# A change to a kernel

A Trainium2 kernel in Tile for eight cores. Each change is traced through the code before it is run; then its result is given, and at the end why.

## The inputs

From the reference program:

~~~python
kernel_name = 'mk_adaln_d1_jaxref_r8_cb75fe'
~~~

The reference program's inputs, by name, type and shape, before any split over the cores:

~~~text
L0_attn_hidden_states: bfloat16 [16, 256, 128]
L0_attn_in_proj_w: bfloat16 [128, 512]
L0_attn_conv_w: bfloat16 [256, 4]
L0_attn_conv_b: bfloat16 [256]
L0_attn_x_proj_w: bfloat16 [256, 96]
L0_attn_dt_proj_w: bfloat16 [64, 256]
L0_attn_dt_proj_b: bfloat16 [256]
L0_attn_dt_ln_w: bfloat16 [64]
L0_attn_b_ln_w: bfloat16 [16]
L0_attn_c_ln_w: bfloat16 [16]
L0_attn_A_log: bfloat16 [256, 16]
L0_attn_D_skip: bfloat16 [256]
L0_attn_out_proj_w: bfloat16 [256, 128]
L0_attn_input_ln_w: bfloat16 [128]
L0_attn_pre_moe_ln_w: bfloat16 [128]
L0_attn_gate_w: bfloat16 [128, 512]
L0_attn_up_w: bfloat16 [128, 512]
L0_attn_down_w: bfloat16 [512, 128]
L0_ffn_w1s: bfloat16 [128, 512]
L0_ffn_w2s: bfloat16 [128, 512]
L0_ffn_w3s: bfloat16 [512, 128]
L0_ffn_W1: bfloat16 [8, 128, 512]
L0_ffn_W2: bfloat16 [8, 128, 512]
L0_ffn_W3: bfloat16 [8, 512, 128]
L0_ffn_Wg: bfloat16 [128, 8]
L0_c: bfloat16 [16, 128]
L0_wmod: bfloat16 [128, 768]
~~~

## The kernel

This version passes the check below.

~~~python
import concourse.bass as bass
import concourse.tile as tile
from concourse import mybir
F32 = mybir.dt.float32
F32R = mybir.dt.float32r
F16 = mybir.dt.float16
BF16 = mybir.dt.bfloat16
AF = mybir.ActivationFunctionType
ALU = mybir.AluOpType
NB = 2
T = 256
P = 128
NS = 16
BIG = 1.0e36
LEAD = 8
def input_shard_spec():
    ax = ("core_a", "core_b", "hbm")
    return {
        "L0_attn_hidden_states": (ax, None, None),
        "L0_c": (ax, None),
    }
def kernel(tc, ins, outs):
    nc = tc.nc
    with tc.sbuf_pool(name="const", bufs=1) as cp, \
            tc.sbuf_pool(name="work", bufs=2) as wp, \
            tc.sbuf_pool(name="scan", bufs=3) as sp, \
            tc.psum_pool(name="pm", bufs=2) as pm, \
            tc.psum_pool(name="pd", bufs=2) as pd, \
            tc.psum_pool(name="pb", bufs=2) as pb, \
            tc.psum_pool(name="pacc", bufs=1) as pacc:
        body(tc, nc, ins, outs, cp, wp, sp, pm, pd, pb, pacc)
def body(tc, nc, ins, outs, cp, wp, sp, pm, pd, pb, pacc):
    V, S, G, PE, SY = nc.vector, nc.scalar, nc.gpsimd, nc.tensor, nc.sync
    A = lambda n: ins["L0_attn_" + n]
    Fi = lambda n: ins["L0_ffn_" + n]
    out = outs[0]
    LNEXP = "natural_log_exp_and_others"
    def ctile(shape, dt, name):
        return cp.tile(shape, dt, name=name)
    def mm(shape=None, dt=F32):
        return pm.tile(shape or [P, 512], dt, tag="mm", name="mm")
    col = lambda a: a.rearrange("(p o) -> p o", o=1)
    x_tok = ctile([P, NB, 2 * P], BF16, "x_tok")
    win = ctile([P, 512], BF16, "win")
    vecs = ctile([P, 8], BF16, "vecs")
    cT = ctile([P, NB], BF16, "cT")
    wmod = wp.tile([P, 768], BF16, tag="zt", name="wmod", bufs=1)
    cw = ctile([P, 2, 4], BF16, "cw")
    alog = ctile([P, 2, NS], BF16, "alog")
    xpw = ctile([P, 2, 96], BF16, "xpw")
    dtw0 = ctile([64, 256], BF16, "dtw0")
    brow0 = ctile([1, 256], BF16, "brow0")
    wout0 = ctile([P, 2, P], BF16, "wout0")
    wg0 = ctile([P, 512], BF16, "wg0")
    wu0 = ctile([P, 512], BF16, "wu0")
    wd0 = ctile([P, 4, P], BF16, "wd0")
    wgate0 = ctile([P, 8], BF16, "wgate0")
    W1 = ctile([P, 9 * 512], BF16, "W1")
    W2 = ctile([P, 9 * 512], BF16, "W2")
    W3 = ctile([P, 9 * 512], BF16, "W3")
    V.memset(vecs[:], 0.0)
    SY.dma_start(out=x_tok[:], in_=A("hidden_states")[:, :, :].rearrange("b (p j) h -> p b (j h)", j=2))
    S.dma_start(out=cT[:], in_=ins["L0_c"][:, :].rearrange("b d -> d b"))
    S.preload_act_table_set(LNEXP)
    SY.dma_start(out=wmod[:], in_=ins["L0_wmod"][:, :])
    SY.dma_start(out=win[:], in_=A("in_proj_w")[:, :])
    SY.dma_start(out=cw[:], in_=A("conv_w")[:, :].rearrange("(c p) k -> p c k", p=P))
    SY.dma_start(out=vecs[:, 0:1], in_=col(A("input_ln_w")[:]))
    SY.dma_start(out=alog[:], in_=A("A_log")[:, :].rearrange("(c p) n -> p c n", p=P))
    SY.dma_start(out=vecs[:, 5:7], in_=A("conv_b")[:].rearrange("(c p) -> p c", p=P))
    SY.dma_start(out=xpw[:], in_=A("x_proj_w")[:, :].rearrange("(c p) m -> p c m", p=P))
    SY.dma_start(out=vecs[0:64, 4:5], in_=col(A("dt_ln_w")[:]))
    SY.dma_start(out=vecs[64:80, 4:5], in_=col(A("b_ln_w")[:]))
    SY.dma_start(out=vecs[96:112, 4:5], in_=col(A("c_ln_w")[:]))
    SY.dma_start(out=dtw0[:], in_=A("dt_proj_w")[:, :])
    SY.dma_start(out=brow0[:, :], in_=A("dt_proj_b")[:].rearrange("(o f) -> o f", o=1))
    SY.dma_start(out=vecs[:, 2:4], in_=A("D_skip")[:].rearrange("(c p) -> p c", p=P))
    SY.dma_start(out=wout0[:], in_=A("out_proj_w")[:, :].rearrange("(c p) m -> p c m", p=P))
    SY.dma_start(out=vecs[:, 1:2], in_=col(A("pre_moe_ln_w")[:]))
    SY.dma_start(out=wg0[:], in_=A("gate_w")[:, :])
    SY.dma_start(out=wu0[:], in_=A("up_w")[:, :])
    SY.dma_start(out=wd0[:], in_=A("down_w")[:, :].rearrange("(c p) m -> p c m", p=P))
    SY.dma_start(out=wgate0[:], in_=Fi("Wg")[:, :])
    SY.dma_start(out=W3[:, 4096:4608].rearrange("p (c m) -> p c m", c=4), in_=Fi("w3s")[:, :].rearrange("(c p) m -> p c m", p=P))
    SY.dma_start(out=W1[:, 4096:4608], in_=Fi("w1s")[:, :])
    SY.dma_start(out=W2[:, 4096:4608], in_=Fi("w2s")[:, :])
    SY.dma_start(out=W1[:, 0:4096].rearrange("p (e i) -> p e i", e=8), in_=Fi("W1")[:, :, :].rearrange("e h i -> h e i"))
    SY.dma_start(out=W2[:, 0:4096].rearrange("p (e i) -> p e i", e=8), in_=Fi("W2")[:, :, :].rearrange("e h i -> h e i"))
    SY.dma_start(out=W3[:, 0:4096].rearrange("p (e c m) -> p e c m", e=8, c=4),
                 in_=Fi("W3")[:, :, :].rearrange("e (c p) m -> p e c m", p=P))
    def diag(out_ap, in_ap, n):
        G.affine_select(out=out_ap, in_=in_ap, pattern=[[0, n], [-1, P]], compare_op=ALU.is_equal,
                        fill=0.0, base=0, channel_multiplier=1)
    def rsq(src, eps, name):
        l = wp.tile([P, T], F32, tag="rsl", name=name + "l")
        S.activation(out=l[:], in_=src, func=AF.Ln, bias=eps[:])
        r = wp.tile([P, T], F32, tag="rsr", name=name + "r")
        S.activation(out=r[:], in_=l[:], func=AF.Exp, scale=-0.5)
        return r
    recv = ctile([P, NB, 8, T], BF16, "recv")
    send = ctile([P, NB, T], BF16, "send")
    onesf = ctile([P, P], F32, "onesf")
    identb = ctile([P, P], BF16, "identb")
    cent32 = ctile([P, P], F32, "cent32")
    centb = ctile([P, P], BF16, "centb")
    epsln = ctile([P, 1], F32, "epsln")
    epsr = ctile([P, 1], F32, "epsr")
    meanr = ctile([P, P], F32R, "meanr")
    wmod32 = wp.tile([P, 768], F32, tag="PT", name="wmod32", bufs=1)
    identh = ctile([P, P], F16, "identh")
    onesr = ctile([P, T], F32R, "onesr")
    vec32 = ctile([P, 8], F32, "vec32")
    lnw, premoe, catw = vec32[:, 0:1], vec32[:, 1:2], vec32[:, 4:5]
    mod = ctile([P, 6, NB], F32, "mod")
    Wk = ctile([P, 4, 256], F32R, "Wk")
    Wz = ctile([P, 256], F32R, "Wz")
    xw = ctile([P, 2, P], F32R, "xw")
    blk = ctile([P, P], F32R, "blk")
    dtw = ctile([P, 256], F32R, "dtw")
    brow = ctile([P, 256], F32R, "brow")
    aneg = ctile([P, 2, NS], F32, "aneg")
    dA = ctile([P, 2 * NS, P], F32R, "dA")
    dD = ctile([P, 2, P], F32R, "dD")
    ones16 = ctile([P, P], F16, "ones16")
    sel = ctile([P, NS, P], F16, "sel")
    wout = ctile([P, 2, P], F32R, "wout")
    wg = ctile([P, 512], F32R, "wg")
    wu = ctile([P, 512], F32R, "wu")
    wd = ctile([P, 4, P], F32R, "wd")
    wgate = ctile([P, 8], F32, "wgate")
    identf = ctile([P, P], F32, "identf")
    tri = ctile([P, P], F16, "tri")
    iotaS = ctile([P, 768], F16, "iotaS")
    iota8 = ctile([P, 8], F32, "iota8")
    thr = ctile([P, 3], F32, "thr")
    ce = ctile([P, 8], F32, "ce")
    ones8 = ctile([P, 8], F32, "ones8")
    mhalf = ctile([P, 2], F32, "mhalf")
    sg = ctile([P, NB], F32, "sg")
    ec = ctile([P, NB], F32, "ec")
    sc = ctile([P, NB], F32, "sc")
    wgp = [ctile([P, 8], F32, "wgp%d" % b) for b in range(NB)]
    L0 = [ctile([P, 8], F32, "L0%d" % b) for b in range(NB)]
    hns = [ctile([P, T + 4], F32R, "hn%d" % b) for b in range(NB)]
    st = [dict() for _ in range(NB)]
    def setup_first():
        G.memset(onesf[:], 1.0)
        G.affine_select(out=identb[:], in_=onesf[:], pattern=[[-1, P]], compare_op=ALU.is_equal, fill=0.0,
                        base=0, channel_multiplier=1)
        V.memset(epsln[:], 1e-5)
        V.memset(epsr[:], 1e-6)
        V.memset(meanr[:].bitcast(F32), 1.0 / P)
        V.memset(ones16[:], 1.0)
        for b in range(NB):
            V.memset(hns[b][:, 0:4].bitcast(F32), 0.0)
        V.tensor_scalar(out=cent32[:], in0=identb[:], scalar1=-1.0 / P, scalar2=None, op0=ALU.add)
        V.tensor_copy(out=centb[:], in_=cent32[:])
        G.affine_select(out=sel[:], in_=ones16[:].unsqueeze(1).to_broadcast([P, NS, P]),
                        pattern=[[-1, NS], [0, P]], compare_op=ALU.is_equal, fill=0.0, base=-96,
                        channel_multiplier=1)
    def setup_mod():
        S.activation(out=ec[:], in_=cT[:], func=AF.Exp, scale=-1.0)
        S.activation(out=ec[:], in_=ec[:], func=AF.Ln, bias=1.0)
        S.activation(out=ec[:], in_=ec[:], func=AF.Exp, scale=-1.0)
        V.tensor_tensor(out=sc[:], in0=ec[:], in1=cT[:], op=ALU.mult)
        V.tensor_copy(out=wmod32[:, 0:256], in_=wmod[:, 0:256])
    def mod_part(ks):
        pmod = mm([P, len(ks), NB])
        for i, k in enumerate(ks):
            PE.matmul(pmod[:, i, :], lhsT=wmod32[:, k * P:(k + 1) * P], rhs=sc[:], start=True, stop=True)
        for i, k in enumerate(ks):
            if k in (1, 4):
                V.tensor_scalar(out=mod[:, k, :], in0=pmod[:, i, :], scalar1=1.0, scalar2=None, op0=ALU.add)
            else:
                V.tensor_copy(out=mod[:, k, :], in_=pmod[:, i, :])
    def setup_wk():
        V.tensor_copy(out=vec32[:, 0:1], in_=vecs[:, 0:1])
        for h in range(2):
            if h:
                yield
            pw = pd.tile([P, 2, 256], F32, tag="pd", name="pw")
            for kk in range(2):
                for c in range(2):
                    PE.matmul(pw[:, kk, c * P:(c + 1) * P],
                              lhsT=cw[:, c, h * 2 + kk:h * 2 + kk + 1].to_broadcast([P, P]),
                              rhs=identb[:], start=True, stop=True)
            for kk in range(2):
                V.scalar_tensor_tensor(out=Wk[:, h * 2 + kk, :], in0=pw[:, kk, :], scalar=lnw, in1=win[:, 0:256],
                                       op0=ALU.mult, op1=ALU.mult)
        V.tensor_scalar(out=Wz[:], in0=win[:, 256:512], scalar1=lnw, scalar2=None, op0=ALU.mult)
    def setup_an():
        S.activation(out=aneg[:], in_=alog[:], func=AF.Exp)
        V.tensor_scalar(out=aneg[:], in0=aneg[:], scalar1=-1.0, scalar2=None, op0=ALU.mult)
        an2 = aneg[:].rearrange("p c n -> p (c n)")
        for i in range(0, 32, 8):
            diag(dA[:, i:i + 8, :], an2[:, i:i + 8].unsqueeze(2).to_broadcast([P, 8, P]), 8)
    def setup_b():
        V.memset(xw[:].bitcast(F32), 0.0)
        V.memset(dtw[:].bitcast(F32), 0.0)
        V.memset(brow[:].bitcast(F32), 0.0)
        V.memset(onesr[:].bitcast(F32), 1.0)
        V.memset(blk[:].bitcast(F32), 0.0)
        V.memset(blk[0:64, 0:64].bitcast(F32), 1.0 / 64)
        V.memset(blk[64:80, 64:80].bitcast(F32), 1.0 / 16)
        V.memset(blk[96:112, 96:112].bitcast(F32), 1.0 / 16)
        V.tensor_copy(out=vec32[:, 5:7], in_=vecs[:, 5:7])
        V.tensor_copy(out=vec32[:, 4:5], in_=vecs[:, 4:5])
        V.tensor_copy(out=xw[:, :, 0:80], in_=xpw[:, :, 0:80])
        V.tensor_copy(out=xw[:, :, 96:112], in_=xpw[:, :, 80:96])
        V.tensor_copy(out=dtw[0:64, :], in_=dtw0[:])
        V.tensor_copy(out=brow[0:1, :], in_=brow0[:])
        V.tensor_copy(out=identh[:], in_=identb[:])
    def setup_late():
        V.tensor_copy(out=vec32[:, 1:4], in_=vecs[:, 1:4])
        diag(dD[:], vec32[:, 2:4].unsqueeze(2).to_broadcast([P, 2, P]), 2)
        V.tensor_copy(out=wout[:], in_=wout0[:])
        V.tensor_scalar(out=wg[:], in0=wg0[:], scalar1=premoe, scalar2=None, op0=ALU.mult)
        V.tensor_scalar(out=wu[:], in0=wu0[:], scalar1=premoe, scalar2=None, op0=ALU.mult)
        V.tensor_copy(out=wd[:], in_=wd0[:])
        V.tensor_copy(out=wgate[:], in_=wgate0[:])
        V.memset(ones8[:], 1.0)
        V.memset(mhalf[:], -0.5)
        yield
        mod_part((2, 3, 4, 5))
        yield
        for k in (2, 5):
            V.tensor_scalar(out=sg[:], in0=mod[:, k, :], scalar1=0.0, scalar2=2.0, op0=ALU.is_ge, op1=ALU.mult)
            V.scalar_tensor_tensor(out=mod[:, k, :], in0=mod[:, k, :], scalar=-1.0, in1=mod[:, k, :], op0=ALU.mult, op1=ALU.max)
            V.tensor_scalar(out=mod[:, k, :], in0=mod[:, k, :], scalar1=0.25, scalar2=None, op0=ALU.max)
            V.scalar_tensor_tensor(out=mod[:, k, :], in0=sg[:], scalar=-1.0, in1=mod[:, k, :], op0=ALU.add, op1=ALU.mult)
        yield
        gws = []
        for b in range(NB):
            gw = wp.tile([P, 8], F32, tag="gw", name="gw")
            V.tensor_scalar(out=gw[:], in0=wgate[:], scalar1=mod[:, 4, b:b + 1], scalar2=None, op0=ALU.mult)
            gws.append(gw)
        pw = mm([P, 2, 2, 8])
        for b in range(NB):
            PE.matmul(pw[:, b, 0, :], lhsT=cent32[:], rhs=gws[b][:], start=True, stop=True)
            PE.matmul(pw[:, b, 1, :], lhsT=mod[:, 3, b:b + 1].to_broadcast([P, P]), rhs=wgate[:], start=True, stop=True)
        yield
        for b in range(NB):
            V.tensor_copy(out=wgp[b][:], in_=pw[:, b, 0, :])
            V.tensor_copy(out=L0[b][:], in_=pw[:, b, 1, :])
        yield
    def setup_pool():
        G.affine_select(out=identf[:], in_=onesf[:], pattern=[[-1, P]], compare_op=ALU.is_equal, fill=0.0,
                        base=0, channel_multiplier=1)
        G.affine_select(out=tri[:], in_=ones16[:], pattern=[[1, P]], compare_op=ALU.is_gt, fill=0.0,
                        base=0, channel_multiplier=-1)
        G.iota(iotaS[:], pattern=[[1, 768]], base=0, channel_multiplier=0, allow_small_or_imprecise_dtypes=True)
        G.iota(iota8[:], pattern=[[1, 8]], base=0, channel_multiplier=0, allow_small_or_imprecise_dtypes=True)
        G.iota(thr[:], pattern=[[64, 3]], base=64, channel_multiplier=0, allow_small_or_imprecise_dtypes=True)
        G.iota(ce[:], pattern=[[-64, 8]], base=448, channel_multiplier=0, allow_small_or_imprecise_dtypes=True)
        G.tensor_copy(out=wmod32[:, 256:768], in_=wmod[:, 256:768])
    def pre_a(b):
        d = st[b]
        pt = mm([P, T])
        for j in range(2):
            PE.matmul(pt[:, j::2], lhsT=x_tok[:, b, j * P:(j + 1) * P], rhs=identb[:], start=True, stop=True)
        xT = ctile([P, T], BF16, "xT%d" % b)
        S.copy(out=xT[:], in_=pt[:])
        yield
        pxc = (pb if b else pacc).tile([P, T], F32, tag="pb" if b else "F0", name="pxc")
        PE.matmul(pxc[:], lhsT=centb[:], rhs=xT[:], start=True, stop=True)
        sq = wp.tile([P, T], F32R, tag="sq", name="sq")
        S.activation(out=sq[:], in_=pxc[:], func=AF.Square)
        yield
        pv = mm([P, T])
        PE.matmul(pv[:], lhsT=meanr[:], rhs=sq[:], start=True, stop=True)
        r = rsq(pv[:], epsln, "ln1")
        yield
        h0 = wp.tile([P, T], F32, tag="h0", name="h0")
        V.scalar_tensor_tensor(out=h0[:], in0=pxc[:], scalar=mod[:, 1, b:b + 1], in1=r[:], op0=ALU.mult, op1=ALU.mult)
        sq2 = wp.tile([P, T], F32R, tag="sq", name="sq2")
        S.activation(out=sq2[:], in_=h0[:], func=AF.Square, bias=mod[:, 0, b:b + 1])
        hT = ctile([P, T], F32, "hT%d" % b)
        G.tensor_scalar(out=hT[:], in0=h0[:], scalar1=mod[:, 0, b:b + 1], scalar2=None, op0=ALU.add)
        yield
        pv2 = mm([P, T])
        PE.matmul(pv2[:], lhsT=meanr[:], rhs=sq2[:], start=True, stop=True)
        r2 = rsq(pv2[:], epsr, "rms1")
        yield
        hn = hns[b]
        V.scalar_tensor_tensor(out=hn[:, 4:T + 4], in0=h0[:], scalar=mod[:, 0, b:b + 1], in1=r2[:], op0=ALU.add, op1=ALU.mult)
        d.update(xT=xT, hT=hT, hn=hn)
        yield
    def in_proj(b):
        d = st[b]
        pxs = pd.tile([P, 2, T], F32, tag="pd", name="pxs")
        for c in range(2):
            for k in range(4):
                PE.matmul(pxs[:, c, :], lhsT=Wk[:, k, c * P:(c + 1) * P], rhs=d["hn"][:, k + 1:k + 1 + T],
                          start=(k == 0), stop=(k == 3))
        d["pxs"] = pxs
    def x_silu(b):
        d = st[b]
        xs = ctile([P, 2, T], F32R, "xs%d" % b)
        for c in range(2):
            S.activation(out=xs[:, c, :], in_=d["pxs"][:, c, :], func=AF.Silu, bias=vec32[:, 5 + c:6 + c])
        d["xs"] = xs
    def z_proj(b):
        pz = pb.tile([P, 2, T], F32, tag="pb", name="pz")
        for c in range(2):
            PE.matmul(pz[:, c, :], lhsT=Wz[:, c * P:(c + 1) * P], rhs=st[b]["hn"][:, 4:T + 4], start=True, stop=True)
        st[b]["pz"] = pz
    def z_silu(b):
        zs = ctile([P, 2, T], F32, "zs%d" % b)
        S.activation(out=zs[:], in_=st[b]["pz"][:], func=AF.Silu)
        st[b]["zs"] = zs
    def x_proj(b):
        d = st[b]
        pp = pacc.tile([P, T], F32, tag="yp" if b else "F0", name="pp")
        for c in range(2):
            PE.matmul(pp[:], lhsT=xw[:, c, :], rhs=d["xs"][:, c, :], start=(c == 0), stop=(c == 1))
        sq3 = wp.tile([P, T], F32R, tag="sq", name="sq3")
        S.activation(out=sq3[:], in_=pp[:], func=AF.Square)
        d.update(pp=pp, sq3=sq3)
    def pre_c(b):
        d = st[b]
        xs, pp, sq3 = d["xs"], d["pp"], d["sq3"]
        pv3 = mm([P, T])
        PE.matmul(pv3[:], lhsT=blk[:], rhs=sq3[:], start=True, stop=True)
        r3 = rsq(pv3[:], epsr, "rms2")
        yield
        pn = wp.tile([P, T], F32R, tag="pn", name="pn", bufs=1)
        V.scalar_tensor_tensor(out=pn[:], in0=pp[:], scalar=catw, in1=r3[:], op0=ALU.mult, op1=ALU.mult)
        pnh = ctile([P, T], F16, "pnh%d" % b)
        V.tensor_copy(out=pnh[:], in_=pn[:])
        pdt = mm([P, 2, T])
        for c in range(2):
            PE.matmul(pdt[:, c, :], lhsT=dtw[:, c * P:(c + 1) * P], rhs=pn[:], start=True, stop=False)
            PE.matmul(pdt[:, c, :], lhsT=brow[:, c * P:(c + 1) * P], rhs=onesr[:], start=False, stop=True)
        pbt = pm.tile([P, 2, P], F16, tag="mm", name="pbt")
        for j in range(2):
            PE.transpose(pbt[:, j, :], pnh[:, j * P:(j + 1) * P], identh[:])
        sgd = wp.tile([P, 2, T], F32, tag="sgd", name="sgd", bufs=1)
        for c in range(2):
            S.activation(out=sgd[:, c, :], in_=pdt[:, c, :], func=AF.Abs)
            S.activation(out=sgd[:, c, :], in_=sgd[:, c, :], func=AF.Exp, scale=-1.0)
            S.activation(out=sgd[:, c, :], in_=sgd[:, c, :], func=AF.Ln, bias=1.0)
        yield
        BT = wp.tile([P, 2, NS], F16, tag="BT", name="BT")
        V.tensor_copy(out=BT[:], in_=pbt[:, :, 64:80])
        d["BT"], d["dB"] = BT, {}
        dt = ctile([P, 2, T], F32R, "dt%d" % b)
        u = wp.tile([P, 2, T], F16, tag="u", name="u", bufs=1)
        uT = ctile([P, 2, 2, P], F16, "uT%d" % b)
        d.update(dt=dt, uT=uT, pnh=pnh, a={}, Cb={})
        if b == 0:
            build_dB(b, 0)
            build_dB(b, 1)
        for c in range(2):
            V.scalar_tensor_tensor(out=dt[:, c, :], in0=pdt[:, c, :], scalar=0.0, in1=sgd[:, c, :], op0=ALU.max, op1=ALU.add)
            V.tensor_tensor(out=u[:, c, :], in0=dt[:, c, :], in1=xs[:, c, :], op=ALU.mult)
            V.memset(dt[:, c, 0:1].bitcast(F32), BIG)
            put = pm.tile([P, 2, P], F16, tag="mm", name="put")
            for j in range(2):
                PE.transpose(put[:, j, :], u[:, c, j * P:(j + 1) * P], identh[:])
            S.copy(out=uT[:, :, c, :], in_=put[:])
            yield
    def build_dB(b, i):
        d = st[b]
        q, j = divmod(i, 2)
        t = sp.tile([P, 4, P], F16, tag="dB", bufs=12, name="dB")
        diag(t[:], d["BT"][:, j, q * 4:(q + 1) * 4].unsqueeze(2).to_broadcast([P, 4, P]), 4)
        d["dB"][q, j] = t
    def front(b, u):
        d = st[b]
        c, q = divmod(u, 8)
        pa = pd.tile([P, 2, T], F32, tag="pd", name="pa")
        for i in range(2):
            PE.matmul(pa[:, i, :], lhsT=dA[:, c * NS + q * 2 + i, :], rhs=d["dt"][:, c, :], start=True, stop=True)
        a = sp.tile([P, 2 * T], F32, tag="a", bufs=LEAD + 2, name="a")
        S.activation(out=a[:], in_=pa[:].rearrange("p n t -> p (n t)"), func=AF.Exp)
        d["a"][u] = a
        if c == 0:
            pc = pd.tile([P, 2, T], F32, tag="pd", name="pc")
            for i in range(2):
                PE.matmul(pc[:, i, :], lhsT=sel[:, q * 2 + i, :], rhs=d["pnh"][:], start=True, stop=True)
            Cb = sp.tile([P, 2, T], F16, tag="Cb", bufs=10, name="Cb")
            S.copy(out=Cb[:], in_=pc[:])
            d["Cb"][q] = Cb
    def drive(b, u):
        d = st[b]
        c, q = divmod(u, 8)
        pbb = pb.tile([P, 2, T], F32, tag="pb", name="pbb")
        for j in range(2):
            PE.matmul(pbb[:, :, j * P:(j + 1) * P], lhsT=d["uT"][:, j, c, :],
                      rhs=d["dB"][q // 2, j][:, (q % 2) * 2:(q % 2) * 2 + 2, :], start=True, stop=True)
        d["pbb", u] = pbb
    def scan(b, u):
        d = st[b]
        q = u % 8
        hs = sp.tile([P, 2 * T], F16, tag="hs", bufs=4, name="hs")
        V.tensor_tensor_scan(out=hs[:], data0=d["a"][u][:], data1=d["pbb", u][:].rearrange("p n t -> p (n t)"), initial=0.0,
                             op0=ALU.mult, op1=ALU.add)
        hc = sp.tile([P, 2, T], F16, tag="hc", bufs=4, name="hc")
        eng = V if u == 15 and b == 1 else G
        eng.tensor_tensor(out=hc[:], in0=hs[:].rearrange("p (n t) -> p n t", n=2), in1=d["Cb"][q][:], op=ALU.mult)
        d["hc", u] = hc
    def collect(b, u):
        d = st[b]
        c, q = divmod(u, 8)
        if u == 0:
            d["yp"] = pacc.tile([P, 2, T], F32, tag="yp", name="yp")
            d["y2"] = ctile([P, 2, T], F32R, "y2%d" % b)
        yp, hc = d["yp"], d["hc", u]
        if q == 0:
            PE.matmul(yp[:, c, :], lhsT=dD[:, c, :], rhs=d["xs"][:, c, :], start=True, stop=False)
        for i in range(2):
            PE.matmul(yp[:, c, :], lhsT=identh[:], rhs=hc[:, i, :], start=False, stop=(q == 7 and i == 1))
    def gate(b, c):
        d = st[b]
        V.tensor_tensor(out=d["y2"][:, c, :], in0=d["yp"][:, c, :], in1=d["zs"][:, c, :], op=ALU.mult)
    def ff(b):
        d = st[b]
        F = pacc.tile([P, 512], F32, tag="yp" if b else "F0", name="F")
        fh = F[:, 0:T]
        ft = F[:, T:512].rearrange("p (j h) -> p j h", j=2)
        y2 = d["y2"]
        def acc(o, l, r, start=False, stop=False):
            PE.matmul(o, lhsT=l, rhs=r, start=start, stop=stop, skip_group_check=True)
        acc(fh, identf[:], d["hT"][:], start=True)
        for c in range(2):
            acc(fh, wout[:, c, :], y2[:, c, :])
        sq = wp.tile([P, T], F32R, tag="sq", name="sq")
        S.activation(out=sq[:], in_=fh, func=AF.Square)
        yield
        fpool, ftag = (pb, "pb") if b else (pm, "mm")
        def bank(shape):
            return fpool.tile(shape, F32, tag=ftag, name="fbank")
        pv = bank([P, T])
        PE.matmul(pv[:], lhsT=meanr[:], rhs=sq[:], start=True, stop=True)
        r = rsq(pv[:], epsr, "rms3")
        yield
        hn = wp.tile([P, T], F32R, tag="hn2", name="hn2", bufs=1)
        V.tensor_tensor(out=hn[:], in0=fh, in1=r[:], op=ALU.mult)
        act = wp.tile([P, 4, T], F32R, tag="act", name="act", bufs=1)
        def ffn(w):
            res = []
            for q in range(2):
                pg = bank([P, 2, T])
                for i in range(2):
                    k = q * 2 + i
                    PE.matmul(pg[:, i, :], lhsT=w[:, k * P:(k + 1) * P], rhs=hn[:], start=True, stop=True)
                res.append(pg)
            return res
        S.preload_act_table_set("silu_and_others")
        pgs = ffn(wg)
        sgs = []
        for q in range(2):
            sgg = wp.tile([P, 2, T], F32, tag="sgg", name="sgg")
            S.activation(out=sgg[:], in_=pgs[q][:], func=AF.Silu)
            sgs.append(sgg)
        S.preload_act_table_set("gelu_and_others" if b else LNEXP)
        if b == 0:
            yield
        pus = ffn(wu)
        yield
        for q in range(2):
            V.tensor_tensor(out=act[:, q * 2:q * 2 + 2, :], in0=pus[q][:], in1=sgs[q][:], op=ALU.mult)
            for k in (q * 2, q * 2 + 1):
                acc(fh, wd[:, k, :], act[:, k, :])
        yield
        x1 = wp.tile([P, T], F32, tag="x1", name="x1", bufs=1)
        V.scalar_tensor_tensor(out=x1[:], in0=fh, scalar=mod[:, 2, b:b + 1], in1=d["xT"][:], op0=ALU.mult, op1=ALU.add)
        pl = bank([P, 2, 8])
        for j in range(2):
            acc(ft[:, j, :], x1[:, j::2], identf[:])
        for j in range(2):
            PE.matmul(pl[:, j, :], lhsT=x1[:, j::2], rhs=wgp[b][:], start=True, stop=True)
        yield
        bs = wp.tile([P, 2, 6], F32, tag="bs", name="bs")
        ba = wp.tile([P, 2, 2], F32, tag="ba", name="ba")
        for j in range(2):
            V.bn_stats(out=bs[:, j, :], in_=ft[:, j, :])
        for j in range(2):
            V.bn_aggr(out=ba[:, j, :], in_=bs[:, j, :])
        ve = wp.tile([P, 2], F32, tag="ve", name="ve")
        V.tensor_scalar(out=ve[:], in0=ba[:, :, 1], scalar1=1e-5, scalar2=None, op0=ALU.add)
        r2 = wp.tile([P, 2], F32, tag="r2", name="r2")
        G.tensor_tensor(out=r2[:], in0=ve[:], in1=mhalf[:], op=ALU.pow)
        yield
        lg = wp.tile([P, 2, 8], F32, tag="lg", name="lg")
        mx = wp.tile([P, 2, 8], F32, tag="mx", name="mx")
        ix = wp.tile([P, 2, 8], mybir.dt.uint32, tag="ix", name="ix")
        xh = wp.tile([P, 2, P], F16, tag="xh", name="xh")
        for j in range(2):
            V.scalar_tensor_tensor(out=lg[:, j, :], in0=pl[:, j, :], scalar=r2[:, j:j + 1], in1=L0[b][:],
                                   op0=ALU.mult, op1=ALU.add)
        for j in range(2):
            V.max_with_indices(out_max=mx[:, j, :], out_indices=ix[:, j, :], in_=lg[:, j, :])
        ixf = wp.tile([P, 2, 1], F32, tag="ixf", name="ixf")
        V.tensor_copy(out=ixf[:], in_=ix[:, :, 0:1])
        V.tensor_scalar(out=xh[:, 0, :], in0=ft[:, 0, :], scalar1=ba[:, 0, 0:1], scalar2=r2[:, 0:1],
                        op0=ALU.subtract, op1=ALU.mult)
        oh = wp.tile([P, 2, 8], F16, tag="oh", name="oh")
        V.tensor_tensor(out=oh[:], in0=iota8[:].unsqueeze(1).to_broadcast([P, 2, 8]), in1=ixf[:].to_broadcast([P, 2, 8]),
                        op=ALU.is_equal)
        pr = bank([P, 3, 8])
        PE.matmul(pr[:, 2, :], lhsT=ones16[:], rhs=oh[:, 0, :], start=True, stop=False)
        PE.matmul(pr[:, 2, :], lhsT=ones16[:], rhs=oh[:, 1, :], start=False, stop=True)
        PE.matmul(pr[:, 0, :], lhsT=tri[:], rhs=oh[:, 0, :], start=True, stop=True)
        PE.matmul(pr[:, 1, :], lhsT=tri[:], rhs=oh[:, 1, :], start=True, stop=False)
        PE.matmul(pr[:, 1, :], lhsT=ones16[:], rhs=oh[:, 0, :], start=False, stop=True)
        V.tensor_scalar(out=xh[:, 1, :], in0=ft[:, 1, :], scalar1=ba[:, 1, 0:1], scalar2=r2[:, 1:2],
                        op0=ALU.subtract, op1=ALU.mult)
        d.update(xh=xh, acc=acc, ft=ft)
        yield
        gtt = wp.tile([P, 8, 3], F32, tag="gtt", name="gtt")
        V.tensor_tensor(out=gtt[:], in0=pr[:, 2, :].unsqueeze(2).to_broadcast([P, 8, 3]),
                        in1=thr[:].unsqueeze(1).to_broadcast([P, 8, 3]), op=ALU.is_gt)
        t1 = wp.tile([P, 2, 8], F32, tag="t1", name="t1")
        V.tensor_tensor(out=t1[:], in0=pr[:, 0:2, :], in1=oh[:], op=ALU.mult)
        nbk = wp.tile([P, 8, 1], F32, tag="nbk", name="nbk")
        V.tensor_reduce(out=nbk[:], in_=gtt[:], axis=mybir.AxisListType.X, op=ALU.add)
        nb2 = nbk[:].rearrange("p e o -> p (e o)")
        rk = wp.tile([P, 2, 1], F32, tag="rk", name="rk")
        V.tensor_reduce(out=rk[:], in_=t1[:], axis=mybir.AxisListType.X, op=ALU.add)
        inc = wp.tile([P, 8], F32, tag="inc", name="inc")
        V.tensor_tensor_scan(out=inc[:], data0=ones8[:], data1=nb2, initial=0.0, op0=ALU.mult, op1=ALU.add)
        if b == 0:
            yield
        dl = wp.tile([P, 8], F32, tag="dl", name="dl")
        V.tensor_tensor(out=dl[:], in0=inc[:], in1=nb2, op=ALU.subtract)
        t3 = wp.tile([P, 2, 1], F32, tag="t3", name="t3")
        V.scalar_tensor_tensor(out=t3[:], in0=ixf[:], scalar=64.0, in1=rk[:], op0=ALU.mult, op1=ALU.add)
        V.scalar_tensor_tensor(out=dl[:], in0=dl[:], scalar=64.0, in1=ce[:], op0=ALU.mult, op1=ALU.add)
        le = wp.tile([P, 3, 8], F32, tag="le", name="le")
        V.tensor_tensor(out=le[:], in0=inc[:].unsqueeze(1).to_broadcast([P, 3, 8]),
                        in1=iota8[:, 0:3].unsqueeze(2).to_broadcast([P, 3, 8]), op=ALU.is_le)
        t2 = wp.tile([P, 2, 8], F32, tag="t2", name="t2")
        V.tensor_tensor(out=t2[:], in0=oh[:], in1=dl[:].unsqueeze(1).to_broadcast([P, 2, 8]), op=ALU.mult)
        ef = wp.tile([P, 3], F32, tag="ef", name="ef")
        V.tensor_reduce(out=ef[:].unsqueeze(2), in_=le[:], axis=mybir.AxisListType.X, op=ALU.add)
        dd = wp.tile([P, 2, 1], F32, tag="dd", name="dd")
        V.tensor_reduce(out=dd[:], in_=t2[:], axis=mybir.AxisListType.X, op=ALU.add)
        ei = wp.tile([P, 3], mybir.dt.int32, tag="ei", name="ei")
        V.tensor_scalar(out=ei[:], in0=ef[:], scalar1=7.0, scalar2=None, op0=ALU.min)
        if b == 0:
            yield
        V.scalar_tensor_tensor(out=dd[:], in0=rk[:], scalar=64.0, in1=dd[:], op0=ALU.is_ge, op1=ALU.mult)
        pos = wp.tile([P, 2, 1], F32, tag="pos", name="pos")
        V.tensor_tensor(out=pos[:], in0=t3[:], in1=dd[:], op=ALU.add)
        Pm = wp.tile([P, 2, 768], F16, tag="Pm", name="Pm")
        for j in range(2):
            V.tensor_scalar(out=Pm[:, j, :], in0=iotaS[:], scalar1=pos[:, j, :], scalar2=None, op0=ALU.is_equal)
        d.update(Pm=Pm, ei=ei)
        yield
    def moe_shared(b):
        d = st[b]
        acc, ft, xh = d["acc"], d["ft"], d["xh"]
        g2, sb, gb = mod[:, 4, b:b + 1], mod[:, 3, b:b + 1], mod[:, 5, b:b + 1]
        pxt = mm([P, T])
        for j in range(2):
            PE.matmul(pxt[:, j * P:(j + 1) * P], lhsT=xh[:, j, :], rhs=identh[:], start=True, stop=True)
        h2 = wp.tile([P, T], F16, tag="h2", name="h2", bufs=1)
        S.activation(out=h2[:], in_=pxt[:], func=AF.Identity, scale=g2, bias=sb)
        gs = wp.tile([P, 4, T], BF16, tag="gs", name="gs", bufs=1)
        for q in range(2):
            p1 = pd.tile([P, 2, T], F32, tag="pd", name="p1")
            for i in range(2):
                k = 4096 + (q * 2 + i) * P
                PE.matmul(p1[:, i, :], lhsT=W1[:, k:k + P], rhs=h2[:], start=True, stop=True)
            ge = wp.tile([P, 2, T], F16, tag="ge", name="ge")
            S.activation(out=ge[:], in_=p1[:], func=AF.Gelu)
            p2 = pd.tile([P, 2, T], F32, tag="pd", name="p2")
            for i in range(2):
                k = 4096 + (q * 2 + i) * P
                PE.matmul(p2[:, i, :], lhsT=W2[:, k:k + P], rhs=h2[:], start=True, stop=True)
            yield
            V.tensor_tensor(out=gs[:, q * 2:q * 2 + 2, :], in0=p2[:], in1=ge[:], op=ALU.mult)
        pzs = mm([P, T])
        for k in range(4):
            PE.matmul(pzs[:], lhsT=W3[:, 4096 + k * P:4096 + (k + 1) * P], rhs=gs[:, k, :], start=(k == 0), stop=(k == 3))
        zsT = wp.tile([P, T], F16, tag="zsT", name="zsT", bufs=1)
        S.activation(out=zsT[:], in_=pzs[:], func=AF.Copy, scale=gb)
        yield
        for j in range(2):
            acc(ft[:, j, :], zsT[:, j * P:(j + 1) * P], identh[:])
        yield
    def moe_permute(b):
        d = st[b]
        xh, Pm = d["xh"], d["Pm"]
        g2, sb = mod[:, 4, b:b + 1], mod[:, 3, b:b + 1]
        _, d["eid"] = nc.values_load_multi_w_load_instructions(
            d["ei"][0:1, :], engines=[mybir.EngineType.PE], min_val=0, max_val=7,
            skip_runtime_bounds_check_because="the count of experts is clamped to 7 when it is written")
        xs = wp.tile([P, 704], F16, tag="xsl", name="xsl", bufs=1)
        for lo, hi in ((512, 704), (0, 512)):
            ps = mm([P, hi - lo])
            for j in range(2):
                PE.matmul(ps[:], lhsT=xh[:, j, :], rhs=Pm[:, j, lo:hi], start=(j == 0), stop=(j == 1))
            S.activation(out=xs[:, lo:hi], in_=ps[:], func=AF.Identity, scale=g2, bias=sb)
        d["xs2"] = xs
        zt = wp.tile([P, 768], F16, tag="zt", name="zt", bufs=1)
        G.memset(zt[:, 704:768], 0.0)
        d["zt"] = zt
        yield
    def moe_experts(b):
        d = st[b]
        acc, ft, Pm, xs, zt, eid = d["acc"], d["ft"], d["Pm"], d["xs2"], d["zt"], d["eid"]
        gb = mod[:, 5, b:b + 1]
        PT = wp.tile([P, 6, T], F16, tag="PT", name="PT", bufs=1)
        z = wp.tile([P, 6, P], F16, tag="z", name="z", bufs=1)
        zp = {}
        gus = {}
        order = (8, 9, 10, 0, 1, 2, 3, 4, 5, 6, 7)
        def wsl(e, W, k):
            return W[:, e * 512 + k * P:e * 512 + (k + 1) * P] if e < 8 else W[:, bass.ds(eid[e - 8] * 512 + k * P, P)]
        def third(e):
            if e in (8, 0, 4):
                zp["t"] = mm([P, 256])
            o = (e % 4) * 64
            for k in range(4):
                PE.matmul(zp["t"][:, o:o + 64], lhsT=wsl(e, W3, k), rhs=gus[e][:, k, :], start=(k == 0), stop=(k == 3))
            if e in (10, 3, 7):
                lo, n = {10: (512, 192), 3: (0, 256), 7: (256, 256)}[e]
                S.activation(out=zt[:, lo:lo + n], in_=zp["t"][:, 0:n], func=AF.Copy, scale=gb)
        def back1(s0):
            pz = mm([P, 2, P], F16)
            for s in range(2):
                PE.transpose(pz[:, s, :], zt[:, (s0 + s) * P:(s0 + s + 1) * P], identh[:])
            return pz
        def back2(s0, pz, stop=False):
            V.tensor_copy(out=z[:, s0:s0 + 2, :], in_=pz[:])
            for s in range(s0, s0 + 2):
                for j in range(2):
                    acc(ft[:, j, :], PT[:, s, j * P:(j + 1) * P], z[:, s, :], stop=(stop and s == s0 + 1 and j == 1))
        pks, ges = {}, {}
        ppt = None
        pz = None
        def finish(i):
            e = order[i]
            gus[e] = wp.tile([P, 4, 64], F16, tag="gu", name="gu", bufs=3)
            V.tensor_tensor(out=gus[e][:], in0=pks[i][:, 1, :, :], in1=ges[i][:], op=ALU.mult)
            third(e)
        for i, e in enumerate(order):
            xe = xs[:, e * 64:(e + 1) * 64]
            pool, tag = (pb, "pb") if b and i % 4 >= 2 else (pd, "pd")
            pk = pool.tile([P, 2, 4, 64], F32, tag=tag, name="pk")
            for m, W in enumerate((W1, W2)):
                for k in range(4):
                    PE.matmul(pk[:, m, k, :], lhsT=wsl(e, W, k), rhs=xe, start=True, stop=True)
            ge = wp.tile([P, 4, 64], F16, tag="ge2", name="ge2", bufs=3)
            S.activation(out=ge[:], in_=pk[:, 0, :, :], func=AF.Gelu)
            pks[i], ges[i] = pk, ge
            if i >= 1:
                finish(i - 1)
            if i in (1, 4):
                h = 1 if i == 1 else 0
                ppt = mm([P, 3, T], F16)
                for s in range(3):
                    for j in range(2):
                        PE.transpose(ppt[:, s, j * P:(j + 1) * P], Pm[:, j, (h * 3 + s) * P:(h * 3 + s + 1) * P], identh[:])
            if i in (2, 5):
                h = 1 if i == 2 else 0
                V.tensor_copy(out=PT[:, h * 3:h * 3 + 3, :], in_=ppt[:])
            if i == 5:
                pz = back1(4)
            if i == 6:
                back2(4, pz)
            if i == 8:
                pz = back1(0)
            if i == 9:
                back2(0, pz)
            yield
        finish(10)
        yield
        pz = back1(2)
        back2(2, pz, stop=True)
        yield
        V.tensor_copy(out=send[:, b, :], in_=ft.rearrange("p j h -> p (j h)"))
        yield
    def chain(*gens):
        for g in gens:
            yield from g
    def take(g, n=1):
        for _ in range(n):
            if next(g, 0) == 0:
                return False
        return True
    with tc.manual_schedule(engines={mybir.EngineType.Activation, mybir.EngineType.PE, mybir.EngineType.DVE, mybir.EngineType.Pool}):
        setup_first()
        p0, p1, wk, late = pre_a(0), pre_a(1), setup_wk(), setup_late()
        take(p0)
        take(p1)
        take(p0)
        setup_mod()
        take(p1)
        take(p0)
        mod_part((0, 1))
        take(p1)
        take(p0)
        take(wk)
        setup_an()
        take(p1)
        take(p0)
        take(wk)
        setup_pool()
        take(p1)
        S.preload_act_table_set("silu_and_others")
        take(p0)
        take(p1)
        in_proj(0)
        setup_b()
        x_silu(0)
        z_proj(0)
        z_silu(0)
        x_proj(0)
        in_proj(1)
        x_silu(1)
        z_proj(1)
        x_proj(1)
        z_silu(1)
        S.preload_act_table_set(LNEXP)
        take(late)
        c0, c1 = pre_c(0), pre_c(1)
        take(c0)
        take(late)
        take(c0)
        take(late)
        take(c0)
        front(0, 0)
        drive(0, 0)
        front(0, 1)
        take(c0)
        nf, nd = 2, 2
        others = chain(c1, late)
        ff0 = ff(0)
        m0 = None
        for g in range(32):
            if g + 1 < 32:
                drive(*divmod(g + 1, 16))
            want = min(g + (3 if g < 6 else 3 + 2 * (g - 5)), g + LEAD + 1, 32)
            while nf < want:
                front(*divmod(nf, 16))
                nf += 1
            if g >= 2 and g != 17:
                collect(*divmod(g - 2, 16))
            if g == 16:
                collect(0, 15)
            while nd < min(8, g * 2 + 4):
                build_dB(0, nd)
                nd += 1
            scan(*divmod(g, 16))
            if g in (9, 25):
                gate(g // 16, 0)
            if g == 16:
                gate(0, 1)
            if 6 <= g < 14:
                build_dB(1, g - 6)
            if g < 16:
                take(others)
            else:
                if g == 16:
                    for _ in others:
                        pass
                if not take(ff0) and nf == 32:
                    if m0 is None:
                        S.preload_act_table_set("gelu_and_others")
                        m0 = chain(moe_shared(0), moe_permute(0), moe_experts(0))
                    take(m0)
        collect(1, 14)
        collect(1, 15)
        gate(1, 1)
        for _ in ff0:
            pass
        S.preload_act_table_set(LNEXP)
        f1 = ff(1)
        take(f1, 4)
        if m0 is None:
            m0 = chain(moe_shared(0), moe_permute(0), moe_experts(0))
        while "xh" not in st[1]:
            take(f1)
            take(m0, 2)
        for _ in m0:
            pass
        s1 = moe_shared(1)
        take(s1)
        for _ in f1:
            pass
        for _ in moe_permute(1):
            pass
        take(s1)
        e1 = moe_experts(1)
        take(e1, 2)
        for _ in s1:
            pass
        for _ in e1:
            pass
    with tc.collective(replica_groups=[list(range(8))], shared_outs=[recv[:]], sems=2) as cc:
        for b in range(NB):
            cc.remote_dma_broadcast_einops(recv[:, b, :, :], send[:, b, :], remote_sem=cc.sems[b], repeat="R p f -> S p R f")
        for b in range(NB):
            cc.wait_inc(cc.sems[b], 16, acquire=[recv[:, b, :, :]])
            SY.dma_start(out=out[:, :, :].rearrange("(r b) (p j) h -> b p r (j h)", b=NB, j=2)[b], in_=recv[:, b, :, :])
~~~

## The check

Each version is built for the chip and then run in the instruction-level simulator with its race detector on. The run must end, and the outputs must be finite and agree with the reference within bounds. A version can fail by a data race, a semaphore race, a deadlock, NaN or inf, wrong values, a read of memory that it has not written, or a refusal by the build. The simulator fills memory that was never written with NaN and refuses most reads of bytes that still belong to an earlier tile. Tile gives a tile its slot at its first write; tiles of one tag take their slots in the order in which the code first writes them, while other ready work may be reordered; a deadlock over slots is found when the kernel is built.

## Change 1, to the kernel above

~~~diff
--- before.py
+++ after.py
@@ -143,7 +143,15 @@
     L0 = [ctile([P, 8], F32, "L0%d" % b) for b in range(NB)]
     hns = [ctile([P, T + 4], F32R, "hn%d" % b) for b in range(NB)]
     st = [dict() for _ in range(NB)]
+    zeros = ctile([P, T], BF16, "zeros")
+    keep = {}
+    def warm(n):
+        for _ in range(n):
+            PE.matmul(keep["o"], lhsT=zeros[:, 0:P], rhs=zeros[:], start=keep["start"], stop=True, skip_group_check=True)
     def setup_first():
+        V.memset(zeros[:], 0.0)
+        keep.update(o=pacc.tile([P, T], F32, tag="yp", name="keep")[:], start=True)
+        warm(8)
         G.memset(onesf[:], 1.0)
         G.affine_select(out=identb[:], in_=onesf[:], pattern=[[-1, P]], compare_op=ALU.is_equal, fill=0.0,
                         base=0, channel_multiplier=1)
@@ -229,11 +237,13 @@
             V.tensor_scalar(out=mod[:, k, :], in0=mod[:, k, :], scalar1=0.25, scalar2=None, op0=ALU.max)
             V.scalar_tensor_tensor(out=mod[:, k, :], in0=sg[:], scalar=-1.0, in1=mod[:, k, :], op0=ALU.add, op1=ALU.mult)
         yield
+        yield
         gws = []
         for b in range(NB):
             gw = wp.tile([P, 8], F32, tag="gw", name="gw")
             V.tensor_scalar(out=gw[:], in0=wgate[:], scalar1=mod[:, 4, b:b + 1], scalar2=None, op0=ALU.mult)
             gws.append(gw)
+        yield
         pw = mm([P, 2, 2, 8])
         for b in range(NB):
             PE.matmul(pw[:, b, 0, :], lhsT=cent32[:], rhs=gws[b][:], start=True, stop=True)
@@ -327,6 +337,7 @@
         V.scalar_tensor_tensor(out=pn[:], in0=pp[:], scalar=catw, in1=r3[:], op0=ALU.mult, op1=ALU.mult)
         pnh = ctile([P, T], F16, "pnh%d" % b)
         V.tensor_copy(out=pnh[:], in_=pn[:])
+        yield
         pdt = mm([P, 2, T])
         for c in range(2):
             PE.matmul(pdt[:, c, :], lhsT=dtw[:, c * P:(c + 1) * P], rhs=pn[:], start=True, stop=False)
@@ -347,13 +358,13 @@
         u = wp.tile([P, 2, T], F16, tag="u", name="u", bufs=1)
         uT = ctile([P, 2, 2, P], F16, "uT%d" % b)
         d.update(dt=dt, uT=uT, pnh=pnh, a={}, Cb={})
-        if b == 0:
-            build_dB(b, 0)
-            build_dB(b, 1)
+        yield
+        yield
         for c in range(2):
             V.scalar_tensor_tensor(out=dt[:, c, :], in0=pdt[:, c, :], scalar=0.0, in1=sgd[:, c, :], op0=ALU.max, op1=ALU.add)
             V.tensor_tensor(out=u[:, c, :], in0=dt[:, c, :], in1=xs[:, c, :], op=ALU.mult)
             V.memset(dt[:, c, 0:1].bitcast(F32), BIG)
+            yield
             put = pm.tile([P, 2, P], F16, tag="mm", name="put")
             for j in range(2):
                 PE.transpose(put[:, j, :], u[:, c, j * P:(j + 1) * P], identh[:])
@@ -363,7 +374,11 @@
         d = st[b]
         q, j = divmod(i, 2)
         t = sp.tile([P, 4, P], F16, tag="dB", bufs=12, name="dB")
-        diag(t[:], d["BT"][:, j, q * 4:(q + 1) * 4].unsqueeze(2).to_broadcast([P, 4, P]), 4)
+        col = d["BT"][:, j, q * 4:(q + 1) * 4].unsqueeze(2).to_broadcast([P, 4, P])
+        if i < 4:
+            V.tensor_tensor(out=t[:], in0=identh[:].unsqueeze(1).to_broadcast([P, 4, P]), in1=col, op=ALU.mult)
+        else:
+            diag(t[:], col, 4)
         d["dB"][q, j] = t
     def front(b, u):
         d = st[b]
@@ -418,25 +433,34 @@
         F = pacc.tile([P, 512], F32, tag="yp" if b else "F0", name="F")
         fh = F[:, 0:T]
         ft = F[:, T:512].rearrange("p (j h) -> p j h", j=2)
-        y2 = d["y2"]
+        d["fh"] = fh
         def acc(o, l, r, start=False, stop=False):
             PE.matmul(o, lhsT=l, rhs=r, start=start, stop=stop, skip_group_check=True)
+        fpool, ftag = (pb, "pb") if b else (pm, "mm")
+        def bank(shape):
+            return fpool.tile(shape, F32, tag=ftag, name="fbank")
+        def hot(n):
+            if b:
+                warm(n)
         acc(fh, identf[:], d["hT"][:], start=True)
+        yield
+        y2 = d["y2"]
         for c in range(2):
             acc(fh, wout[:, c, :], y2[:, c, :])
         sq = wp.tile([P, T], F32R, tag="sq", name="sq")
         S.activation(out=sq[:], in_=fh, func=AF.Square)
-        yield
-        fpool, ftag = (pb, "pb") if b else (pm, "mm")
-        def bank(shape):
-            return fpool.tile(shape, F32, tag=ftag, name="fbank")
+        hot(3)
+        yield
+        yield
         pv = bank([P, T])
         PE.matmul(pv[:], lhsT=meanr[:], rhs=sq[:], start=True, stop=True)
         r = rsq(pv[:], epsr, "rms3")
+        hot(8)
         yield
         hn = wp.tile([P, T], F32R, tag="hn2", name="hn2", bufs=1)
         V.tensor_tensor(out=hn[:], in0=fh, in1=r[:], op=ALU.mult)
         act = wp.tile([P, 4, T], F32R, tag="act", name="act", bufs=1)
+        yield
         def ffn(w):
             res = []
             for q in range(2):
@@ -454,22 +478,28 @@
             S.activation(out=sgg[:], in_=pgs[q][:], func=AF.Silu)
             sgs.append(sgg)
         S.preload_act_table_set("gelu_and_others" if b else LNEXP)
-        if b == 0:
-            yield
+        hot(4)
+        yield
+        yield
         pus = ffn(wu)
+        hot(3)
         yield
         for q in range(2):
             V.tensor_tensor(out=act[:, q * 2:q * 2 + 2, :], in0=pus[q][:], in1=sgs[q][:], op=ALU.mult)
-            for k in (q * 2, q * 2 + 1):
-                acc(fh, wd[:, k, :], act[:, k, :])
+        yield
+        for k in range(4):
+            acc(fh, wd[:, k, :], act[:, k, :])
+        hot(3)
         yield
         x1 = wp.tile([P, T], F32, tag="x1", name="x1", bufs=1)
         V.scalar_tensor_tensor(out=x1[:], in0=fh, scalar=mod[:, 2, b:b + 1], in1=d["xT"][:], op0=ALU.mult, op1=ALU.add)
+        yield
         pl = bank([P, 2, 8])
         for j in range(2):
             acc(ft[:, j, :], x1[:, j::2], identf[:])
         for j in range(2):
             PE.matmul(pl[:, j, :], lhsT=x1[:, j::2], rhs=wgp[b][:], start=True, stop=True)
+        hot(6)
         yield
         bs = wp.tile([P, 2, 6], F32, tag="bs", name="bs")
         ba = wp.tile([P, 2, 2], F32, tag="ba", name="ba")
@@ -481,6 +511,7 @@
         V.tensor_scalar(out=ve[:], in0=ba[:, :, 1], scalar1=1e-5, scalar2=None, op0=ALU.add)
         r2 = wp.tile([P, 2], F32, tag="r2", name="r2")
         G.tensor_tensor(out=r2[:], in0=ve[:], in1=mhalf[:], op=ALU.pow)
+        yield
         yield
         lg = wp.tile([P, 2, 8], F32, tag="lg", name="lg")
         mx = wp.tile([P, 2, 8], F32, tag="mx", name="mx")
@@ -498,15 +529,16 @@
         oh = wp.tile([P, 2, 8], F16, tag="oh", name="oh")
         V.tensor_tensor(out=oh[:], in0=iota8[:].unsqueeze(1).to_broadcast([P, 2, 8]), in1=ixf[:].to_broadcast([P, 2, 8]),
                         op=ALU.is_equal)
+        V.tensor_scalar(out=xh[:, 1, :], in0=ft[:, 1, :], scalar1=ba[:, 1, 0:1], scalar2=r2[:, 1:2],
+                        op0=ALU.subtract, op1=ALU.mult)
+        d.update(xh=xh, acc=acc, ft=ft)
+        yield
         pr = bank([P, 3, 8])
         PE.matmul(pr[:, 2, :], lhsT=ones16[:], rhs=oh[:, 0, :], start=True, stop=False)
         PE.matmul(pr[:, 2, :], lhsT=ones16[:], rhs=oh[:, 1, :], start=False, stop=True)
         PE.matmul(pr[:, 0, :], lhsT=tri[:], rhs=oh[:, 0, :], start=True, stop=True)
         PE.matmul(pr[:, 1, :], lhsT=tri[:], rhs=oh[:, 1, :], start=True, stop=False)
         PE.matmul(pr[:, 1, :], lhsT=ones16[:], rhs=oh[:, 0, :], start=False, stop=True)
-        V.tensor_scalar(out=xh[:, 1, :], in0=ft[:, 1, :], scalar1=ba[:, 1, 0:1], scalar2=r2[:, 1:2],
-                        op0=ALU.subtract, op1=ALU.mult)
-        d.update(xh=xh, acc=acc, ft=ft)
         yield
         gtt = wp.tile([P, 8, 3], F32, tag="gtt", name="gtt")
         V.tensor_tensor(out=gtt[:], in0=pr[:, 2, :].unsqueeze(2).to_broadcast([P, 8, 3]),
@@ -521,6 +553,7 @@
         inc = wp.tile([P, 8], F32, tag="inc", name="inc")
         V.tensor_tensor_scan(out=inc[:], data0=ones8[:], data1=nb2, initial=0.0, op0=ALU.mult, op1=ALU.add)
         if b == 0:
+            yield
             yield
         dl = wp.tile([P, 8], F32, tag="dl", name="dl")
         V.tensor_tensor(out=dl[:], in0=inc[:], in1=nb2, op=ALU.subtract)
@@ -539,6 +572,7 @@
         ei = wp.tile([P, 3], mybir.dt.int32, tag="ei", name="ei")
         V.tensor_scalar(out=ei[:], in0=ef[:], scalar1=7.0, scalar2=None, op0=ALU.min)
         if b == 0:
+            yield
             yield
         V.scalar_tensor_tensor(out=dd[:], in0=rk[:], scalar=64.0, in1=dd[:], op0=ALU.is_ge, op1=ALU.mult)
         pos = wp.tile([P, 2, 1], F32, tag="pos", name="pos")
@@ -633,9 +667,8 @@
         pz = None
         def finish(i):
             e = order[i]
-            gus[e] = wp.tile([P, 4, 64], F16, tag="gu", name="gu", bufs=3)
+            gus[e] = wp.tile([P, 4, 64], F16, tag="gu", name="gu", bufs=4)
             V.tensor_tensor(out=gus[e][:], in0=pks[i][:, 1, :, :], in1=ges[i][:], op=ALU.mult)
-            third(e)
         for i, e in enumerate(order):
             xe = xs[:, e * 64:(e + 1) * 64]
             pool, tag = (pb, "pb") if b and i % 4 >= 2 else (pd, "pd")
@@ -648,6 +681,8 @@
             pks[i], ges[i] = pk, ge
             if i >= 1:
                 finish(i - 1)
+            if i >= 2:
+                third(order[i - 2])
             if i in (1, 4):
                 h = 1 if i == 1 else 0
                 ppt = mm([P, 3, T], F16)
@@ -657,16 +692,18 @@
             if i in (2, 5):
                 h = 1 if i == 2 else 0
                 V.tensor_copy(out=PT[:, h * 3:h * 3 + 3, :], in_=ppt[:])
-            if i == 5:
+            if i == 6:
                 pz = back1(4)
-            if i == 6:
+            if i == 7:
                 back2(4, pz)
-            if i == 8:
+            if i == 9:
                 pz = back1(0)
-            if i == 9:
+            if i == 10:
                 back2(0, pz)
             yield
         finish(10)
+        third(6)
+        third(7)
         yield
         pz = back1(2)
         back2(2, pz, stop=True)
@@ -721,29 +758,49 @@
         take(late)
         take(c0)
         take(late)
+        take(c0, 2)
+        build_dB(0, 0)
+        build_dB(0, 1)
+        build_dB(0, 2)
+        for i in range(4, 8):
+            build_dB(0, i)
+        take(c0, 2)
+        front(0, 0)
         take(c0)
-        front(0, 0)
         drive(0, 0)
+        build_dB(0, 3)
         front(0, 1)
-        take(c0)
-        nf, nd = 2, 2
+        take(c0, 2)
+        nf = 2
         others = chain(c1, late)
         ff0 = ff(0)
         m0 = None
+        def fill():
+            nonlocal m0
+            if g < 16:
+                take(others)
+                return
+            if not take(ff0) and nf == 32:
+                if m0 is None:
+                    S.preload_act_table_set("gelu_and_others")
+                    m0 = chain(moe_permute(0), moe_shared(0), moe_experts(0))
+                take(m0)
         for g in range(32):
             if g + 1 < 32:
                 drive(*divmod(g + 1, 16))
-            want = min(g + (3 if g < 6 else 3 + 2 * (g - 5)), g + LEAD + 1, 32)
-            while nf < want:
+            if nf < min(32, g + LEAD + 1):
                 front(*divmod(nf, 16))
                 nf += 1
             if g >= 2 and g != 17:
                 collect(*divmod(g - 2, 16))
             if g == 16:
                 collect(0, 15)
-            while nd < min(8, g * 2 + 4):
-                build_dB(0, nd)
-                nd += 1
+            if g == 15:
+                for _ in others:
+                    pass
+                take(ff0)
+            if g != 16:
+                fill()
             scan(*divmod(g, 16))
             if g in (9, 25):
                 gate(g // 16, 0)
@@ -751,41 +808,40 @@
                 gate(0, 1)
             if 6 <= g < 14:
                 build_dB(1, g - 6)
-            if g < 16:
-                take(others)
-            else:
-                if g == 16:
-                    for _ in others:
-                        pass
-                if not take(ff0) and nf == 32:
-                    if m0 is None:
-                        S.preload_act_table_set("gelu_and_others")
-                        m0 = chain(moe_shared(0), moe_permute(0), moe_experts(0))
-                    take(m0)
+            if g != 16:
+                fill()
+            if g >= 8 and nf < min(32, g + LEAD + 1):
+                front(*divmod(nf, 16))
+                nf += 1
         collect(1, 14)
+        f1 = ff(1)
         collect(1, 15)
         gate(1, 1)
+        keep.update(o=st[0]["fh"], start=False)
         for _ in ff0:
             pass
         S.preload_act_table_set(LNEXP)
-        f1 = ff(1)
-        take(f1, 4)
+        take(f1, 2)
         if m0 is None:
-            m0 = chain(moe_shared(0), moe_permute(0), moe_experts(0))
+            m0 = chain(moe_permute(0), moe_shared(0), moe_experts(0))
+        take(f1, 7)
         while "xh" not in st[1]:
             take(f1)
-            take(m0, 2)
+            take(m0)
+        s1 = moe_shared(1)
+        while take(f1):
+            take(m0)
         for _ in m0:
-            pass
-        s1 = moe_shared(1)
-        take(s1)
-        for _ in f1:
             pass
         for _ in moe_permute(1):
             pass
+        e1 = moe_experts(1)
         take(s1)
-        e1 = moe_experts(1)
-        take(e1, 2)
+        take(e1)
+        take(s1)
+        take(e1)
+        take(s1)
+        take(e1)
         for _ in s1:
             pass
         for _ in e1:
~~~

### Trace

1. Hunks in order.
 - New SBUF `zeros` [128,256] bf16; `warm(n)` issues zero matmuls into `keep["o"]`, first a `pacc` tile of tag `yp`.
 - `setup_late` gains two yields. `pre_c` gains yields and loses its `build_dB` calls.
 - `build_dB` for `i < 4` becomes a VectorE multiply by `identh`.
 - `ff` is split by more yields; `y2` is read after the first one; `d["fh"]` is new; `hot(n)` acts for b=1; `pr` moves after `xh`.
 - `moe_experts`: `gu` bufs 3→4, `third` one trip later, `back1/back2` moved.
 - Driver: new order of dB builds, fronts, fills; `m0` runs permute before shared; the tail interleaves `s1` and `e1`.

2. Space. Added bytes per partition: `zeros` 512, one `gu` slot 512. Is the total near the limit? Summed with 32-byte padding: const 113,216 (W1–W3 27,648, dA 16,384, recv 8,192, `zeros` included); work 48,192 (Pm 6,144, act 4,096, sgg 4,096, gu 2,048); scan 20,480+12,288+10,240+4,096+4,096 = 51,200. Total 212,608. The Trainium skill (SBUF) gives 224 − 16, about 208 KiB = 212,992. It fits with a couple of hundred bytes left, which is thin but positive. PSUM: 2+2+2 plus F0 and yp = 8 banks, unchanged.

3. `warm` at the start. `V.memset(zeros[:], 0.0)` precedes it; out is [128,256] fp32 within one bank, bf16 operands, start=True. Who next wants `yp`? `pp` of `x_proj(1)`, long after; the eight matmuls are the only accessors, so the slot frees. `hot` cannot touch that stale AP: with b=0 it does nothing, and `keep.update(o=st[0]["fh"], start=False)` runs before `take(f1, 2)`.

4. `warm` into `st[0]["fh"]`. Does it damage batch 0? `acc(fh, identf..., start=True)` cleared that bank once and set the bits on columns 0–255; by the Trainium skill (PSUM) a matmul without `first_mm` adds where the bit is set and clears nothing. So zero is added to `fh`, and `ft` at columns 256–511 keeps data and bits. `fh` is last read by `x1` in ff0, drained before. No later tile takes F0. VectorE reads of `ft` in the same tile are tracked by bank, so no collision.

5. yp chain. keep → pp(1) → yp(0) → yp(1) → F(1). `collect(0,0)` at g=2 needs pp(1) released: its last read is `pn` in c1's second step, and fill runs twice at g=0, so that is done. yp(1) at g=18 follows `gate(0,1)` at g=16. F(1) follows `gate(1,1)`. F0: F(0) at g=15 follows pp(0), read in c0's second step.

6. c0 by hand, nine yields. Takes 1, 2 (pn, pnh), then 3, 4 by `take(c0, 2)`: step 3 gives pdt, pbt, sgd; step 4 gives BT and updates `dt`, `uT`, `pnh`. Then dB 0,1,2,4..7 read BT. Takes 5, 6: empty, then dt and u for c=0 and BIG. `front(0,0)` reads dt c=0 and pnh: written. Take 7: uT c=0; `drive(0,0)` reads dB[0,0] and dB[0,1]: built. dB 3 (q=1, j=1) is first needed by drive(0,2) at g=1: built. Takes 8, 9: c=1. Tag `mm`: pdt lives to step 8, pbt frees at BT, put0 takes that slot, put1 follows put0's copy. pmod, taken between, is read at once.

7. VectorE `build_dB`. identh[p,k]·BT[p,n] is BT at k=p and 0 elsewhere, the same as the select; BT is finite. `identh` comes from `setup_b`. Both inputs are SBUF at partition 0, so the quadrant hazard is absent. The local `col` shadows the lambda only inside the function.

8. Main-loop slots.
 - Fronts: nf is 3 after g=0, 10 after g=7, 16 after g=10, 22 after g=13, 32 at g=23; never above g+9. Before scan(g) the live `a` tiles are g..g+8, nine of ten.
 - Cb: eight for b=0, indices 16 and 17 at g=11 fill ten; index 18 at g=12 needs q=0 free, last read by scan 8. Index 23 at g=15 needs q=5, scan 13. Closed.
 - dB: the 13th tile at g=10 needs tile 0, last read by drive(0,9) at g=8; the 16th at g=13 can take the slot of i=3, the fourth to come free, last read by drive(0,11) at g=10. Twelve suffice.
 - BT(1) exists after c1's fourth step (g=1), before g=6. c1 and the rest of `late` take 13 steps, finished by g=6.

9. ff0. Is `y2` complete when read? Step 1 at g=15; g=16 skips both fills; step 2 at g=17, after `gate(0,1)`. It has 21 yields: 1 at g=15, then two per g through g=26. At g=27 it is exhausted and nf is 32, so m0 starts. `mm` is used only by ff0 between, then only by m0. `fill` has `nonlocal m0`, and g, nf are names of `body`: legal.

10. moe_experts by hand. i=1: ppt. i=2: third(8) opens zp, then PT copy frees ppt. i=4: third(10) writes zt 512:704 and closes zp; ppt again. i=5: third(0) opens zp. i=6: `back1(4)` reads zt 512:768, with 704:768 set by the memset. i=7: `back2(4)` reads PT 4,5 (copied at i=2). i=8: third(3) writes zt 0:256. i=9: third(4), `back1(0)`. i=10: third(5), `back2(0)`. Tail: third(6), third(7) write 256:512, then `back1(2)`. Every expert runs once, and at most two `mm` tiles are live. `gu` live is two.

11. Tail: does pd deadlock? s1 step 1 leaves p2(q0); e1 i=0 puts pk0 in pd; s1 step 2 issues gs q0, then p1 and p2 for q1; e1 i=1 wants pk1 in pd while pk0 and p2(q1) hold both slots. In text order `finish(0)` comes after pk1, which looks fatal. But `finish(0)` is on VectorE, behind only gs q0, and reads pk0 and ges[0], neither of which needs pk1. It frees pk0, then PE writes pk1. No cycle. `mm`: ppt is live and pzs is freed by `zsT`, so third(8) at i=2 gets a slot.

12. f1 beside m0. f1's banks come from pb, where drives are done; m0(0) uses pd and mm. Shared work tags: Pm and xh have two slots; x1, act, hn2 of batch 0 were read inside ff0. zt, PT, xsl, z of batch 1 follow the drain of m0. f1's 17 yields: nine taken, xh at the 15th, the rest in `while take(f1)`, so Pm and ei exist before `moe_permute(1)`.

13. Weighing. No fault found. The riskiest new access is the zero matmul into batch 0's live bank, closed by `start=False` with `fh` dead and its bits set; next are the couple of hundred spare bytes and the pd hand-over of step 11. The forecast is that the version runs to the end with right values.

Verdict before the run: it passes the check (chance of passing: 84 in 100).

### Result

The version passed the check.

## Why change 1 passed

A near version read memory that it had not written, or went out of bounds:

~~~text
concourse.bass_interp.WorkerFailure: Worker process crashed during simulation: 1 (exit code 1), 2 (exit code 1), 3 (exit code 1), 4 (exit code 1), 5 (exit code 1), 6 (exit code 1), 7 (exit code 1), 8 (exit code 1)
Worker 1 raised RuntimeError: Attempt to read data for sbuf tensor uT0_444 (id: 104) accessed memory that's uninitialized
(The other workers' errors are in this exception's `raised`, and on stderr.)
~~~

From that version to this one:

~~~diff
--- before.py
+++ after.py
@@ -771,5 +771,5 @@
         build_dB(0, 3)
         front(0, 1)
-        take(c0)
+        take(c0, 2)
         nf = 2
         others = chain(c1, late)
~~~

The place that could most easily have broken is the hand-run stepping of `pre_c(0)`. The change adds five yields on its path: one before `pdt`, two after `d.update(dt=dt, uT=uT, ...)`, and one inside each trip of the `c` loop before `put`. The generator now has nine yields. Each `S.copy(out=uT[:, :, c, :], in_=put[:])` runs only when its step is taken: c=0 in the seventh, c=1 in the ninth.

The driver takes 1, 1, 2, 2, 1 and finally `take(c0, 2)`, nine in all, so both copies are issued. `drive(0, u)` reads `d["uT"][:, j, c, :]`, and c becomes 1 at u=8, which is driven at g=7.

The near version ends with `take(c0)`, eight takes. It writes `dt` and `u` for c=1 and stops at the yield before `put`. Nothing resumes `c0` later, since `others = chain(c1, late)` leaves it out. The c=1 half of `uT0` is then never written, and the message names exactly `uT0_444` as uninitialized. The read is likely the one in `drive(0, 8)`, as the message does not name it. The rule is the code's own count of yields against takes, plus the simulator's refusal of unwritten bytes.

On a chip. No chip run of this version is shown, and a pass in the simulator leaves that open.

The trace in hindsight. Step 6 decided it: it counted nine yields and placed the c=1 work at "Takes 8, 9", which is the line the near version breaks. Step 13 ranked other risks first and did not name this one.

Step 8's "never above g+9" holds: `nf` is 10 after g=7, reaches g+9 at g=13 and is 32 at g=23. Step 9's 21 yields and step 12's 17 recount correctly. 

The pass settles the thin SBUF fit of step 2, whose three pool sums recount to 212,608, and the `pd` hand-over of step 11.

To carry over. When yields are added to a generator that a driver steps by fixed `take` counts, recount yields against takes and check that the last write, here the c=1 copy into `uT`, is issued before its first reader.
